# Gated cross-attention layer with a sampled feed-forward matrix, operands split in halves

A Trainium2 kernel in raw Bass, and a series of changes to it. Each change is traced through the code, then its result is given.

A prologue projects the context to values and then walks the list VISITS: TensorE projects the context to keys, folds Wq into the keys and Wo into the values, and works through pairs of PSUM banks in the order ROUND, while ScalarE and VectorE take the results out as high and low halves. Power-of-two scales come from bounds gathered in columns of red, where each bound has a fixed number of parts and a semaphore parts_ready that counts them. The main loop then runs over NT tiles of 128 rows: normalisation of x, a DMA transpose, scores, a softmax with its maximum, the value product, and a gated feed-forward whose matrix is picked from logits and u. GpSimd does small constants and splits, and the sync queue issues the loads, transposes and stores. All ordering between the engines and the DMAs is by explicit semaphores.

## The inputs

The reference program's inputs, by name, type and shape:

~~~text
x: float32 [4, 2048, 512]
ctx_768: float32 [4, 77, 384]
g_xattn: float32 [1]
g_ffn: float32 [1]
L0_xattn_Wq: float32 [512, 1024]
L0_xattn_Wk: float32 [384, 1024]
L0_xattn_Wv: float32 [384, 1024]
L0_xattn_Wo: float32 [1024, 512]
L0_xattn_bo: float32 [512]
L0_ffn_W: float32 [8, 512, 512]
L0_ffn_b: float32 [8, 512]
L0_ffn_logits: float32 [8]
L0_ffn_u: float32 [8]
~~~

## The kernel

This version passes the check below. Parts that the changes do not touch are left out, as marked.

~~~python
from contextlib import ExitStack
import concourse.bass as bass
from concourse import mybir
ALU = mybir.AluOpType
ACT = mybir.ActivationFunctionType
AX = mybir.AxisListType
F32 = mybir.dt.float32
F16 = mybir.dt.float16
U32 = mybir.dt.uint32
P = 128
HEADS = 16
DH = 64
EPS = 1e-5
FOLD_BITS = 7
XN_BITS = 8
PROB_BITS = 14
WF_BITS = 12
FLOOR = 1e-15
def flamingo_layer(nc, x, ctx_in, g_xattn, g_ffn, wq, wk, wv, wo, bo, ffn_w, ffn_b, logits, u, out):
    B, SQ, D = x.shape
    _, J, CD = ctx_in.shape
    ID = HEADS * DH
    HJ = HEADS * J
    NOPS = ffn_w.shape[0]
    KT = D // P
    CT = CD // P
    HP = ID // P
    BJ = B * J
    JS = J - 1
    HS = HEADS * JS
    BS = B * JS
    NQ = SQ // P
    NC = -(-HJ // P)
    PW = 2 * J
    CORE = DH
    REST = J - CORE
    MAIN = HEADS * CORE // P
    BODY = (NC - 1) * P
    TAIL = HJ - BODY
    TH = TAIL // 2
    LOW = NC * P
    KEYS = 2 * NC * P
    SIDE = 4 * P
    FOURS = HP // 2
    assert BODY == (MAIN + 1) * P and TAIL % 2 == 0 and TAIL + TH <= P
    HB = 512 // J
    BANKS = [(h, min(h + HB, HEADS)) for h in range(0, HEADS, HB)]
    NT = B * NQ
    RING = 2 * B
    FIRST = 6
    LOOPS = (NT - 2 - FIRST) // RING
    HD = D // 2
    PAIRS = NT // 2 - 1
    PRODUCTS = 7
    assert B == 4 and D == 512 and len(BANKS) == 3 and (NT - 2 - FIRST) % RING == 0
    with ExitStack() as stack:
        def sb(name, shape, dt=F32):
            return stack.enter_context(nc.sbuf_tensor(name, shape, dt))
        def sem(name):
            return stack.enter_context(nc.semaphore(name))
# ... lines 61 to 66 left out
        A_WORDS = B * HJ
# ... lines 68 to 84 left out
        MAIN_WORDS = B * 2 * MAIN * D // 2
# ... lines 86 to 91 left out
        def at(start, words):
            return work[:, start:start + words]
# ... lines 94 to 139 left out
        pick_area = sb("pick_area", [P, 88])
        pick, pick_idx = pick_area[0:1, 0:80], pick_area[0:1, 80:88].bitcast(U32)
        cst = sb("cst", [P, 32])
        stats = sb("stats", [P, 64])
        red = sb("red", [P, 64])
        VV, WO, KK, WQ, WF = range(5)
        FROM = [0, 6, 11, 16, 19]
        PARTS = [5, 4, 4, 2, 1]
        amax, top, pow2, rcp = red[:, 24:29], red[:, 29:34], red[:, 34:39], red[:, 39:44]
        scale_v, scale_q, scale_f, back_o = red[:, 44:45], red[:, 45:46], red[:, 46:47], red[:, 47:48]
        def part_of(m, n):
            return red[:, FROM[m] + n:FROM[m] + n + 1]
        def parts_of(m):
            return red[:, FROM[m]:FROM[m] + PARTS[m] + 1]
# ... lines 154 to 162 left out
        banks = stack.enter_context(nc.psum_tensor("banks", [P, 8, 512], F32))
        S_BANKS = 4
# ... lines 165 to 213 left out
        def tile(o, m, lag):
            return o + (m + lag) // RING, (m + lag) % RING
        def valid(o):
            return not isinstance(o, int) or 0 <= o < NT // RING
        def nth(o, m, per=1):
            return o * (RING * per) + m * per
        def nth_pair(o, m, per=1):
            return o * (RING // 2 * per) + m // 2 * per
        def number(o, m):
            return o * RING + m if isinstance(o, int) else None
        def is_tile(o, m, *n):
            return number(o, m) in n
        def positive(o, m, back):
            return not isinstance(o, int) or o * RING + m - back >= 0
# ... lines 228 to 231 left out
        GROUPS = 4
# ... lines 233 to 245 left out
        AS_LOADED, AS_SUMMED = (0, 1, 6), (4, 3, 2, 5)
# ... lines 247 to 250 left out
        PIECES = [(0, 2), (2, 3)]
        EARLY = BANKS[1][1] * CORE // P
        def turned_early(o, m):
            return is_tile(o, m, 0, NT - 1)
# ... lines 255 to 273 left out
        UNITS = KT * HP
        VALUES = B * FOURS
        ROUND = [0, 4, 6, 2]
        STAGED_VALUES = [3, 6, 9, 12, 14]
        STAGED_KEYS = [3, 7, 11, 15, 19, 23, 30]
        V_GROUPS = [(0, 2), (2, 4), (4, 6), (6, 7), (7, 8)]
        PROJECT, REMAINDER, VALUE, SPREAD, TURN, KEY, PASS = range(7)
        VISITS = [(PROJECT, 0), (PROJECT, 1), (PROJECT, 2), (REMAINDER, 0), (VALUE, 0), (PROJECT, 3), (REMAINDER, 1), (VALUE, 1),
                  (SPREAD, 0), (TURN, 0), (REMAINDER, 2), (VALUE, 2), (REMAINDER, 3), (KEY, 0), (KEY, 1), (VALUE, 3), (TURN, 1),
                  (PASS, 0), (KEY, 2), (KEY, 3), (VALUE, 4), (PASS, 1), (KEY, 4), (KEY, 5), (VALUE, 5), (TURN, 2), (KEY, 6), (KEY, 7), (VALUE, 6),
                  (KEY, 8), (KEY, 9), (VALUE, 7), (TURN, 3), (KEY, 10), (KEY, 11), (VALUE, 8), (KEY, 12), (KEY, 13), (VALUE, 9),
                  (KEY, 14), (KEY, 15)]
        for n in range(10, VALUES):
            VISITS += [(VALUE, n)] + [(KEY, v) for v in (16 + (n - 10) * 8 // 6, 17 + (n - 10) * 8 // 6) if v < 16 + (n - 9) * 8 // 6]
        VISITS += [(KEY, v) for v in range(UNITS - HP, UNITS)]
# ... lines 289 to 292 left out
        def pair_of(kind, n=0):
            return ROUND[place_of(kind, n) % len(ROUND)]
# ... lines 295 to 297 left out
        LAST_FOLDED = (1, 2, 3, 0)
# ... lines 299 to 304 left out
        def key_staged(v):
            return v in STAGED_KEYS
        def key_staged_before(v):
            return sum(key_staged(n) for n in range(v))
        def highs_after(n):
# ... lines 310 to 337 left out
        def _(sp):
            for n in range(2):
                half = slice(n * B // 2, (n + 1) * B // 2)
                sp.dma_start(ctx_raw[:, half, :], ctx_in[half, :, :].rearrange("b j n -> j b n")).then_inc(ctx_loaded[n], 16)
            for k in range(CT):
                sp.dma_start(wv_raw[:, k, :], wv[k * P:(k + 1) * P, :]).then_inc(wv_loaded[k], 16)
            sp.dma_start(pick[0:1, 0:NOPS], logits.rearrange("(a n) -> a n", a=1)).then_inc(small_loaded, 16)
            sp.dma_start(pick[0:1, 8:8 + NOPS], u.rearrange("(a n) -> a n", a=1)).then_inc(small_loaded, 16)
            for n, gate in enumerate((g_xattn, g_ffn)):
                sp.dma_start(gate_in[:, n:n + 1], gate.rearrange("(a n) -> a n", a=1).to_broadcast([P, 1])).then_inc(gates_loaded, 16)
            sp.dma_start(room_b, bo.rearrange("(a n) -> a n", a=1).to_broadcast([P, D])).then_inc(bo_loaded, 16)
            for n in range(4):
                rows = slice(n * HP // 4, (n + 1) * HP // 4)
                sp.dma_start(wo_raw[:, rows, :], wo.rearrange("(h p) n -> p h n", p=P)[:, rows, :]).then_inc(wo_loaded[n], 16)
            for n in range(2):
                cols = slice(n * ID // 2, (n + 1) * ID // 2)
                sp.dma_start(wk_raw[:, :, cols], wk.rearrange("(k p) n -> p k n", p=P)[:, :, cols]).then_inc(wk_loaded[n], 16)
            sp.wait_ge(idx_ready, 1)
            op = sp.value_load(pick_idx[0:1, 0:1], min_val=0, max_val=NOPS - 1)
            sp.dma_start(wf_raw, ffn_w[bass.ds(op, 1), :, :].rearrange("o (k p) n -> p (o k) n", p=P)).then_inc(wf_loaded, 16)
            for n in range(2):
                rows = slice(n * KT // 2, (n + 1) * KT // 2)
                sp.dma_start(wq_raw[:, rows, :], wq.rearrange("(k p) n -> p k n", p=P)[:, rows, :]).then_inc(wq_loaded[n], 16)
            sp.dma_start(xr[:, 0, :], x[0, 0:P, :]).then_inc(x_loaded[0], 16)
            def due(semaphore, count):
                sp.wait_ge(semaphore, count)
                sp.sem_inc(turn_due, 1)
            def turn_x(o1, m1):
                due(x_lo, nth(o1, m1) + 1)
                if positive(o1, m1, 1) and not is_tile(o1, m1, 1):
                    due(s_done, nth(o1, m1, len(BANKS)))
                sp.dma_start_transpose(xT_place(o1, m1).rearrange("p s k n -> p (s k) n"),
                                       xs.rearrange("p s n -> p (s n)")).then_inc(xT_turned, 16)
            def load_x(ol, ml):
# ... lines 372 to 375 left out
                batch, rows = rows_of(ol, ml)
                sp.dma_start(xr[:, ml, :], x[batch, rows, :]).then_inc(x_loaded[ml], 16)
            def turn_group(g, last=False):
                sp.dma_start_transpose(group_place(g).rearrange("p s j k n -> p (s j k) n"),
                                       group_stage(g, last).rearrange("p s n -> p (s n)")).then_inc(last_turned if last else x2T_turned, 16)
            sp.wait_ge(pads_set, 1)
            for t in range(KT):
                sp.wait_ge(side_lo, 4 * (t + 1))
                sp.dma_start_transpose(vw_side[:, t].rearrange("p b c n -> p (b c) n"),
                                       sides[:, t].rearrange("p b n -> p (b n)")).then_inc(side_turned, 16)
            sp.wait_ge(bo_ready, 3)
            sp.wait_ge(side_turned, 16 * KT)
            for b in range(B):
                for s in range(2):
                    sp.dma_start(vw_side[TAIL + TH:TAIL + TH + 1, :, b, 2 * s + 1, :],
                                 bo_split[0:1, s, :].rearrange("p (t n) -> p t n", t=KT)).then_inc(bo_set, 16)
            sp.wait_ge(v_folded, 4 * VALUES)
            sp.dma_start(xr[:, 1, :], x[1, 0:P, :]).then_inc(x_loaded[1], 16)
            sp.wait_ge(bo_set, 16 * 2 * B)
            turn_x(0, 0)
            sp.wait_ge(v_stage_lo, len(STAGED_VALUES))
            sp.wait_ge(side_lo, 4 * KT)
            sp.dma_start(wf_raw, ffn_w[bass.ds(op, 1), :, :].rearrange("o (k p) n -> p (o k) n", p=P)).then_inc(wf_again, 16)
            sp.wait_ge(k_stage_lo, key_staged_before(UNITS))
            turn_x(0, 1)
            def step(o, m):
                o1, m1 = tile(o, m, 1)
                if m % 2 == 0:
                    ended = tile(o, m, -6)
                    if valid(ended[0]) and paired(*ended) and not is_tile(o, m, NT):
                        store_pair(*ended)
# ... lines 407 to 437 left out
                if is_tile(o, m, NT - 1):
                    sp.wait_ge(s_done, len(BANKS) * NT)
                    sp.dma_start(corner_raw, ffn_w[bass.ds(op, 1), 0:HD, HD:D].rearrange("o (k p) n -> p (o k) n", p=P)).then_inc(corner_loaded, 16)
                if valid(o):
                    turned = probs_place(o, m)
                    early = turned_early(o, m)
                    if not positive(o, m, 1):
                        sp.wait_ge(pad_zeroed, 2)
                    elif not early:
                        due(o_done, nth(o, m))
                    if is_tile(o, m, 1):
                        sp.dma_start(bias, ffn_b[bass.ds(op, 1), :].to_broadcast([P, D])).then_inc(bias_loaded, 16)
                    if early:
                        for s, half_ready in enumerate((p_hi, p_lo)):
                            due(half_ready, nth(o, m, 4) + 2)
# ... lines 453 to 467 left out
            def store_pair(o, m):
                sp.wait_ge(f_added, nth_pair(o, m, PRODUCTS) + PRODUCTS)
                for half in range(2):
                    batch, rows = rows_of(o, m + half)
                    sp.dma_start(out[batch, rows, :], xr[:, m + half, :]).then_inc(out_stored[m + half], 16)
            def turn_lone(n):
                place, stage = lone_turned[n - 2 * PAIRS], lone_stage[n - 2 * PAIRS]
# ... lines 475 to 478 left out
            def store_lone(n):
                o, m = tile(0, 0, n)
                batch, rows = rows_of(o, m)
                if n == NT - 1:
                    for half in range(2):
                        cols = slice(half * HD, (half + 1) * HD)
                        sp.wait_ge(out_ready, 2 * (n - 2 * PAIRS) + half + 1)
                        sp.dma_start(out[batch, rows, cols], xr[:, m, cols]).then_inc(out_stored[m], 16)
                else:
                    sp.wait_ge(out_ready, 2 * (n - 2 * PAIRS) + 2)
                    sp.dma_start(out[batch, rows, :], xr[:, m, :]).then_inc(out_stored[m], 16)
            steps(sp, step)
            for r in range(RING):
                sp.wait_ge(out_stored[r], 16 * (NT // RING) + (16 if r == (NT - 1) % RING else 0))
        @block.gpsimd
        def _(pool):
            nc.gpsimd.memset(ident, 0.0).then_inc(ident_zero, 1)
            pool.wait_ge(ident_zero, 1)
            nc.gpsimd.affine_select(out=ident, in_=ident, compare_op=ALU.not_equal, fill=1.0, base=0,
                                    pattern=[[-1, P]], channel_multiplier=1).then_inc(ident_ready, 1)
            nc.gpsimd.memset(red[:, 0:24], FLOOR).then_inc(floor_set, 1)
            nc.gpsimd.memset(neg_half, -0.5).then_inc(consts_set, 1)
            nc.gpsimd.memset(eps, EPS).then_inc(consts_set, 1)
            nc.gpsimd.memset(neg_one, -1.0).then_inc(consts_set, 1)
            pool.wait_ge(consts_set, 3)
            def x_scale(q1, b1):
                pool.wait_ge(x_var, nth(q1, b1) + 1)
                nc.gpsimd.tensor_tensor(ve1, mv1[:, 1:2], eps, ALU.add).then_inc(ve1_ready, 1)
                nc.gpsimd.tensor_tensor(nmean1, mv1[:, 0:1], neg_one, ALU.mult).then_inc(ve1_ready, 1)
                pool.wait_ge(ve1_ready, nth(q1, b1, 2) + 2)
                nc.gpsimd.tensor_tensor(rstd1, ve1, neg_half, ALU.pow).then_inc(x_rstd, 1)
                pool.wait_ge(x_rstd, nth(q1, b1, 2) + 1)
                nc.gpsimd.tensor_tensor(nm1, nmean1, rstd1, ALU.mult).then_inc(x_rstd, 1)
            for b in range(B):
                keys = ctxT[:, :, b * J:(b + 1) * J]
                pool.wait_ge(ctxT_copied, b + 1)
                nc.gpsimd.tensor_tensor(ctxT_from_last[:, :, b * JS:(b + 1) * JS], keys[:, :, 0:JS], keys[:, :, JS:J].to_broadcast([P, CT, JS]),
                                        ALU.subtract).then_inc(ctxT_shifted, 1)
            nc.gpsimd.memset(sides.rearrange("p t b (s n) -> p (t b s) n", s=2)[:, :, 2 * P - (P - TAIL - TH):2 * P], 0.0).then_inc(pads_set, 1)
            def side_split(t):
# ... lines 519 to 521 left out
                pool.wait_ge(side_hi, t + 1)
                nc.gpsimd.tensor_tensor(side[:, :, 2 * P:3 * P], value[:, :, 0:P], side[:, :, 0:P], ALU.subtract).then_inc(side_lo, 1)
                for n, at in enumerate((P + TAIL, 3 * P + TAIL)):
                    half = slice(P + n * TH, P + (n + 1) * TH)
                    nc.gpsimd.tensor_tensor(side[:, :, at:at + TH], value[:, :, half], side[:, :, half], ALU.subtract).then_inc(side_lo, 1)
                nc.gpsimd.tensor_copy(side[:, :, 3 * P:3 * P + TAIL], side[:, :, P:P + TAIL]).then_inc(side_lo, 1)
            def value_split(n):
# ... lines 529 to 606 left out
        def _(act):
# ... lines 608 to 612 left out
            act.wait_ge(pick_step, 2)
            nc.scalar.activation(pick[0:1, 24:32], pick[0:1, 16:24], ACT.Exp, accum_out=pick[0:1, 32:33]).then_inc(pick_step, 1)
            act.wait_ge(pick_step, 3)
            nc.scalar.activation(pick[0:1, 33:34], pick[0:1, 32:33], ACT.Ln).then_inc(pick_step, 1)
            nc.scalar.activation(pick[0:1, 40:48], pick[0:1, 8:16], ACT.Ln).then_inc(pick_step, 1)
            act.wait_ge(pick_step, 5)
            nc.scalar.activation(pick[0:1, 48:56], pick[0:1, 40:48], ACT.Ln, scale=-1.0).then_inc(pick_step, 1)
            act.wait_ge(gates_loaded, 32)
            nc.scalar.activation(gates, gate_in, ACT.Tanh).then_inc(gate_ready, 1)
            def x_normalized(o1, m1):
                act.wait_ge(x_rstd, nth(o1, m1, 2) + 2)
                if not is_tile(o1, m1, 0, 1):
                    act.wait_ge(xT_turned, nth(o1, m1, 16))
                    act.wait_ge(p_lo, nth(o1, m1, 4) - 4)
                nc.scalar.activation(xn_place(o1, m1), xr[:, m1, :], ACT.Identity, bias=nm1, scale=rstd1).then_inc(xn_ready, 1)
            def x_high(o1, m1):
                act.wait_ge(xn_ready, nth(o1, m1) + 1)
# ... lines 630 to 632 left out
            for h0, h1 in V_GROUPS:
                act.wait_ge(v_done, h1)
                nc.scalar.copy(vT[:, h0:h1, :], banks[:, h0:h1, 0:BJ]).then_inc(v_copied, 1)
            def copy_k(n):
                act.wait_ge(k_done, 2 * n + 2)
                nc.scalar.copy(kT[:, 2 * n:2 * n + 2, :],
                               banks[:, pair_of(PROJECT, n):pair_of(PROJECT, n) + 2, 0:BS]).then_inc(k_copied, 1)
            copy_k(0)
            act.wait_ge(scale_v_ready, 1)
            act.wait_ge(v_copied, len(V_GROUPS))
            nc.scalar.activation(vT[:, 5:HP, :], vT[:, 5:HP, :], ACT.Copy, scale=scale_v).then_inc(v_scaled_end, 1)
            def side_copied(t):
                act.wait_ge(side_done, 2 * (t + 1))
                if t == 0:
                    act.wait_ge(parts_ready[WF], 1)
                if t >= 2:
                    act.wait_ge(side_lo, 4 * (t - 1))
                for e in range(2):
                    place = side_stage[t % 2].rearrange("p b (i e m) -> p b i e m", i=FOURS, e=2)[:, :, :, e, :]
                    value = banks[:, pair_of(REMAINDER, t) + e, 0:B * HP * REST].rearrange("p (b i m) -> p b i m", b=B, i=FOURS)
                    nc.scalar.copy(place, value).then_inc(side_staged, 1)
            def value_high(n):
                first = pair_of(VALUE, n)
                act.wait_ge(v_folded, 4 * (n + 1))
                if n >= VALUES - FOURS:
                    act.wait_ge(side_turned, 16 * KT)
                if staged(n):
                    m = staged_before(n)
                    if m == 1:
                        act.wait_ge(side_lo, 4 * KT)
                    if m >= 2:
                        act.wait_ge(v_stage_lo, m - 1)
                    nc.scalar.copy(v_stage[m % 2], banks[:, first:first + 2, :]).then_inc(v_staged, 1)
                else:
                    nc.scalar.copy(value_chunks(n, 0), banks[:, first:first + 2, :]).then_inc(vw_hi, 1)
            def key_high(v):
                k, h = key_unit(v)
                first = pair_of(KEY, v)
                act.wait_ge(a_done, 2 * (v + 1))
                if key_staged(v):
                    n = key_staged_before(v)
                    if n >= 2:
                        act.wait_ge(k_stage_lo, n - 1)
                    nc.scalar.copy(k_stage[n % 2], banks[:, first:first + 2, 0:BS]).then_inc(k_staged, 1)
                else:
                    nc.scalar.copy(pair_of_heads(k, 0, h), pair_banks(first)).then_inc(a_hi, 1)
            def copy_q(n):
                first = pair_of(TURN, n)
                act.wait_ge(wqT_done, 2 * n + 2)
                act.wait_ge(scale_q_ready, 1)
                nc.scalar.activation(wqT[:, 2 * n:2 * n + 2, :], banks[:, first:first + 2, :], ACT.Copy, scale=scale_q).then_inc(wqT_copied[n % 2], 1)
            for kind, n in VISITS:
                if kind == PROJECT and n > 0:
                    copy_k(n)
                if kind == REMAINDER:
                    side_copied(n)
                if kind == VALUE:
                    value_high(n)
                if kind == KEY:
                    key_high(n)
                if kind == TURN and n % 2 == 1:
# ... lines 694 to 699 left out
            def exponentials(o, m, k):
                h0, h1 = BANKS[k]
                act.wait_ge(nmx_ready, nth(o, m, len(BANKS)) + k + 1)
                o1, m1 = tile(o, m, 1)
                if k == 2 and valid(o1):
                    act.wait_ge(x_lo, nth(o1, m1) + 1)
                for h in range(h0, h1):
                    place = place_of_head(h)
                    nc.scalar.activation(probs_of(place, place + 1), s_heads(m, k)[:, h - h0, :], ACT.Exp,
                                         bias=nmx[:, h:h + 1], scale=exp_scale, accum_out=sums[:, place:place + 1]).then_inc(exp_done, 1)
            def probs_high(o, m, n):
                h0, h1 = heads_of(PIECES[n])
# ... lines 712 to 761 left out
            def step(o, m):
                o1, m1 = tile(o, m, 1)
                pair = tile(o, m, -4 if m % 2 == 0 else -3)
                grouped = valid(pair[0]) and paired(*pair)
                if is_tile(o, m, NT + 1):
                    lone_high(NT - 1)
                if valid(o1):
                    x_normalized(o1, m1)
                    x_high(o1, m1)
                if grouped:
                    group_high_of(*pair, 2 if m % 2 == 0 else 0)
                if is_tile(o, m, 0):
                    weights_high(AS_LOADED[:2])
                if valid(o):
                    exponentials(o, m, 0)
                    exponentials(o, m, 1)
                if is_tile(o, m, 2):
                    act.wait_ge(bias_loaded, 16)
                    act.wait_ge(gate_ready, 1)
                    nc.scalar.activation(bias, bias, ACT.Copy, scale=gates[:, 1:2]).then_inc(bias_ready, 1)
                if grouped:
                    if is_tile(o, m, NT):
                        corner_high()
                    group_high_of(*pair, 3 if m % 2 == 0 else 1)
                    if is_tile(o, m, NT):
                        lone_high(NT - 2)
                if valid(o):
                    exponentials(o, m, 2)
                    probs_high(o, m, 0)
                    probs_high(o, m, 1)
                    act.wait_ge(p_hi, nth(o, m, 4) + 4)
                    nc.scalar.copy(ps.rearrange("p (s n) -> p s n", s=2)[:, :, HJ:HJ + TH],
                                   ps[:, BODY:HJ].rearrange("p (s n) -> p s n", s=2)).then_inc(p_tail, 1)
                if is_tile(o, m, 0):
                    weights_high(AS_LOADED[2:])
                if is_tile(o, m, 1):
                    weights_high(AS_SUMMED)
            steps(act, step)
        @block.vector
        def _(dve):
# ... lines 802 to 814 left out
            def part(m, n, data):
                return nc.vector.tensor_reduce(part_of(m, n), data, AX.XY, ALU.max, apply_absolute_value=True).then_inc(parts_ready[m], 1)
            def largest(m):
                dve.wait_ge(parts_ready[m], PARTS[m])
                nc.vector.reduce_max(amax[:, m:m + 1], parts_of(m), AX.X).then_inc(amax_ready[m], 1)
            def power_of_two(m, bank, at=0):
                dve.wait_ge(amax_spread[m], 1)
                nc.vector.reduce_max(top[:, m:m + 1], banks[:, bank, at:at + P], AX.X).then_inc(pow_step[m], 1)
                dve.wait_ge(pow_step[m], 1)
                nc.vector.tensor_scalar(pow2[:, m:m + 1].bitcast(U32), top[:, m:m + 1].bitcast(U32), 0x7F800000, None,
                                        ALU.bitwise_and).then_inc(pow_step[m], 1)
                dve.wait_ge(pow_step[m], 2)
                nc.vector.reciprocal(rcp[:, m:m + 1], pow2[:, m:m + 1]).then_inc(pow_step[m], 1)
            def x_moments(o1, m1):
                dve.wait_ge(x_loaded[m1], o1 * 16 + 16)
                nc.vector.bn_stats(bn1, xr[:, m1, :]).then_inc(x_stats, 1)
            def x_variance():
                nc.vector.bn_aggr(mv1, bn1).then_inc(x_var, 1)
            def x_low(o1, m1):
                dve.wait_ge(x_hi, nth(o1, m1) + 1)
                low(xs[:, 1, :], xn_place(o1, m1), 2.0 ** XN_BITS, xs[:, 0, :]).then_inc(x_lo, 1)
            def value_part(n):
                dve.wait_ge(v_copied, n + 1)
                part(VV, n, vT[:, V_GROUPS[n][0]:V_GROUPS[n][1], :])
            def key_part(n):
                dve.wait_ge(k_copied, n + 1)
                part(KK, n, kT[:, 2 * n:2 * n + 2, :])
            dve.wait_ge(floor_set, 1)
            for n in range(4):
                dve.wait_ge(wo_loaded[n], 16)
                part(WO, n, wo_raw[:, n * HP // 4:(n + 1) * HP // 4, :])
            largest(WO)
            dve.wait_ge(bo_loaded, 16)
            nc.vector.tensor_reduce(bo_scale, room_b, AX.X, ALU.max, apply_absolute_value=True).then_inc(bo_parts, 1)
            dve.wait_ge(bo_parts, 1)
            nc.vector.tensor_scalar(bo_scale, bo_scale, FLOOR, None, ALU.max).then_inc(bo_parts, 1)
            dve.wait_ge(bo_parts, 2)
            nc.vector.tensor_scalar(bo_scale.bitcast(U32), bo_scale.bitcast(U32), 0x7F800000, None, ALU.bitwise_and).then_inc(bo_parts, 1)
            dve.wait_ge(bo_parts, 3)
            nc.vector.reciprocal(rcp_bo, bo_scale).then_inc(bo_parts, 1)
            value_part(0)
            value_part(1)
            value_part(2)
            power_of_two(WO, 2)
            value_part(3)
            value_part(4)
            largest(VV)
            power_of_two(VV, 3)
            dve.wait_ge(pow_step[WO], 3)
            dve.wait_ge(pow_step[VV], 3)
            nc.vector.scalar_tensor_tensor(out=scale_v, in0=rcp[:, VV:VV + 1], scalar=2.0 ** FOLD_BITS, in1=rcp[:, WO:WO + 1],
                                           op0=ALU.mult, op1=ALU.mult).then_inc(bo_parts, 1)
            dve.wait_ge(bo_parts, 5)
            nc.vector.tensor_scalar(rcp_bo, rcp_bo, 2.0 ** PROB_BITS, scale_v, ALU.mult, ALU.min).then_inc(bo_parts, 1)
            dve.wait_ge(bo_parts, 6)
            nc.vector.tensor_copy(scale_v, rcp_bo).then_inc(scale_v_ready, 1)
            dve.wait_ge(scale_v_ready, 1)
            for h0, h1 in ((0, 1), (1, 2), (2, 5)):
                nc.vector.tensor_scalar(vT[:, h0:h1, :], vT[:, h0:h1, :], scale_v, None, ALU.mult).then_inc(v_scaled, 1)
            def value_low(n):
                if staged(n):
                    return
                first = pair_of(VALUE, n)
                dve.wait_ge(vw_hi, highs_after(n))
                nc.vector.tensor_tensor(value_chunks(n, 1), banks[:, first:first + 2, :], value_chunks(n, 0), ALU.subtract).then_inc(vw_lo, 1)
            def key_low(v):
                if key_staged(v):
# ... lines 882 to 884 left out
                if v in (UNITS - HP, UNITS - HP + 1):
                    first = pair_of(KEY, v)
                    nc.vector.memset(banks[:, first:first + 2, HB * JS:HB * J], 0.0).then_inc(last_zeroed, 1)
                nc.vector.tensor_tensor(pair_of_heads(k, 1, h), pair_banks(pair_of(KEY, v)), pair_of_heads(k, 0, h),
                                        ALU.subtract).then_inc(a_lo, 1)
            def copy_q(n):
                first = pair_of(TURN, n)
                dve.wait_ge(wqT_done, 2 * n + 2)
                dve.wait_ge(scale_q_ready, 1)
                nc.vector.tensor_scalar(wqT[:, 2 * n:2 * n + 2, :], banks[:, first:first + 2, :], scale_q, None, ALU.mult).then_inc(wqT_copied[0], 1)
            def scales():
                back = 2.0 ** -FOLD_BITS
                nc.vector.tensor_scalar(scale_f, rcp[:, WF:WF + 1], 2.0 ** WF_BITS, None, ALU.mult).then_inc(scale_f_ready, 1)
                nc.vector.scalar_tensor_tensor(out=exp_scale, in0=pow2[:, KK:KK + 1], scalar=back * 2.0 ** -XN_BITS * DH ** -0.5,
                                               in1=pow2[:, WQ:WQ + 1], op0=ALU.mult, op1=ALU.mult).then_inc(exp_scale_ready, 1)
                nc.vector.reciprocal(back_o, scale_v).then_inc(o_scale_ready, 1)
                dve.wait_ge(gate_ready, 1)
                nc.vector.scalar_tensor_tensor(out=f_scale, in0=pow2[:, WF:WF + 1], scalar=2.0 ** (-WF_BITS - XN_BITS),
                                               in1=gates[:, 1:2], op0=ALU.mult, op1=ALU.mult).then_inc(f_scale_ready, 1)
                dve.wait_ge(exp_scale_ready, 1)
                nc.vector.tensor_scalar(nexp_scale, exp_scale, -1.0, None, ALU.mult).then_inc(exp_scale_ready, 1)
                dve.wait_ge(o_scale_ready, 1)
                nc.vector.scalar_tensor_tensor(out=o_scale, in0=back_o, scalar=2.0 ** -PROB_BITS, in1=gates[:, 0:1],
                                               op0=ALU.mult, op1=ALU.mult).then_inc(o_scale_ready, 1)
            dve.wait_ge(wf_loaded, 16)
            part(WF, 0, wf_raw)
            largest(WF)
            key_part(0)
            key_part(1)
            nc.vector.tensor_scalar(room_b, room_b, scale_v, None, ALU.mult).then_inc(bo_ready, 1)
            dve.wait_ge(bo_ready, 1)
            nc.vector.tensor_copy(bo_split[0:1, 0, :], room_b[0:1, :]).then_inc(bo_ready, 1)
            dve.wait_ge(bo_ready, 2)
            nc.vector.tensor_tensor(bo_split[0:1, 1, :], room_b[0:1, :], bo_split[0:1, 0, :], ALU.subtract).then_inc(bo_ready, 1)
            for kind, n in VISITS:
                if kind == VALUE:
                    value_low(n)
                if kind == KEY:
                    key_low(n)
                if kind == TURN and n % 2 == 0:
                    copy_q(n)
                if kind == PROJECT and n >= 2:
                    key_part(n)
                if (kind, n) == (PROJECT, 2):
                    for half in range(2):
                        dve.wait_ge(wq_loaded[half], 16)
                        part(WQ, half, wq_raw[:, half * KT // 2:(half + 1) * KT // 2, :])
                    largest(WQ)
                if (kind, n) == (PROJECT, 3):
                    largest(KK)
                if kind == SPREAD:
                    first = pair_of(SPREAD)
                    power_of_two(KK, first)
                    power_of_two(WQ, first + 1)
                    dve.wait_ge(pow_step[KK], 3)
                    dve.wait_ge(pow_step[WQ], 3)
                    nc.vector.scalar_tensor_tensor(out=scale_q, in0=rcp[:, KK:KK + 1], scalar=2.0 ** FOLD_BITS, in1=rcp[:, WQ:WQ + 1],
                                                   op0=ALU.mult, op1=ALU.mult).then_inc(scale_q_ready, 1)
                    power_of_two(WF, first, P)
                if (kind, n) == (PROJECT, 3):
                    x_moments(0, 0)
                    dve.wait_ge(x_stats, 1)
                    x_variance()
                if (kind, n) == (KEY, 1):
                    x_low(0, 0)
                if (kind, n) == (KEY, 12):
                    scales()
                if (kind, n) == (KEY, 24):
                    x_moments(0, 1)
                if (kind, n) == (KEY, 25):
                    dve.wait_ge(x_stats, 2)
                    x_variance()
            NB = len(BANKS)
            def maxima(o, m, k):
# ... lines 959 to 961 left out
                dve.wait_ge(mx_ready, nth(o, m, NB) + k + 1)
                nc.vector.tensor_scalar(nmx[:, h0:h1], mx[:, h0:h1], nexp_scale, None, ALU.mult).then_inc(nmx_ready, 1)
            def softmax(o, m, n):
                h0, h1 = heads_of(PIECES[n])
# ... lines 966 to 968 left out
                dve.wait_ge(rsum_ready, nth(o, m, 2) + n + 1)
                nc.vector.tensor_tensor(values, values, factors.unsqueeze(2).to_broadcast([P, h1 - h0, J]), ALU.mult).then_inc(p_ready, 1)
            def probs_low(o, m, n):
                h0, h1 = heads_of(PIECES[n])
# ... lines 973 to 1131 left out
        def _(pe):
            def split_products(ps, lhs, rhs, first, last, onto=False):
                for n, (l, r) in enumerate(((0, 0), (0, 1), (1, 0))):
                    mm = nc.tensor.matmul(ps, lhs(l), rhs(r), start=first and n == 0, stop=last and n == 2, skip_group_check=onto)
                return mm
            def spread(m, bank, at=0):
                pe.wait_ge(amax_ready[m], 1)
                nc.tensor.transpose(banks[:, bank, at:at + P], amax[:, m:m + 1].to_broadcast([P, P]), ident).then_inc(amax_spread[m], 1)
            def keep_running(count, bank=HP - 1):
                for _ in range(count):
                    nc.tensor.transpose(banks[:, bank, 0:P], ident, ident)
            pe.wait_ge(ident_ready, 1)
            keep_running(18)
            for b in range(B):
                pe.wait_ge(ctx_loaded[b // (B // 2)], 16)
                for k in range(CT):
                    mm = nc.tensor.transpose(banks[:, b, k * J:(k + 1) * J], ctx_raw[:, b, k * P:(k + 1) * P], ident[0:J, 0:J])
                mm.then_inc(ctxT_done, 1)
            keep_running(8)
            pe.wait_ge(ctxT_copied, B)
            for k in range(CT):
                pe.wait_ge(wv_loaded[k], 16)
                for h in range(HP):
                    mm = nc.tensor.matmul(banks[:, h, 0:BJ], wv_raw[:, k, h * P:(h + 1) * P], ctxT[:, k, :],
                                          start=k == 0, stop=k == CT - 1)
                    if k == CT - 1:
                        mm.then_inc(v_done, 1)
            def keys_of(h):
                if h == 0:
                    pe.wait_ge(ctxT_shifted, B)
                if h % (HP // 2) == 0:
                    pe.wait_ge(wk_loaded[h // (HP // 2)], 16)
                for k in range(CT):
                    mm = nc.tensor.matmul(banks[:, pair_of(PROJECT, h // 2) + h % 2, 0:BS], wk_raw[:, k, h * P:(h + 1) * P], ctxT_from_last[:, k, :],
                                          start=k == 0, stop=k == CT - 1)
                mm.then_inc(k_done, 1)
# ... lines 1168 to 1213 left out
            def value_unit(n):
                b, four = n // FOURS, n % FOURS
                first = pair_of(VALUE, n)
                for a in range(2):
                    for e in range(2):
                        rows, h = slice(DH * e, DH * e + DH), 2 * four + a
                        nc.tensor.matmul(banks[CORE * a:CORE * (a + 1), first + e, :], vT[rows, h, b * J:b * J + CORE], wo_raw[rows, h, :],
                                         start=True, stop=True).then_inc(v_folded, 1)
            def key_fold(v):
                k, h = key_unit(v)
                for e in range(2):
                    rows = slice(DH * e, DH * e + DH)
                    nc.tensor.matmul(banks[:, pair_of(KEY, v) + e, 0:BS], wqT[rows, h, k * P:(k + 1) * P], kT[rows, h, :],
                                     start=True, stop=True).then_inc(a_done, 1)
            for place, (kind, n) in enumerate(VISITS):
                if kind == PASS:
                    continue
                if kind == PROJECT and n == 0:
                    pe.wait_ge(v_copied, 2)
                    spread(WO, 2)
                taken_before(place)
                if kind == PROJECT:
                    keys_of(2 * n)
                    keys_of(2 * n + 1)
                if (kind, n) == (PROJECT, 0):
                    spread(VV, 3)
                if (kind, n) == (REMAINDER, 0):
                    pe.wait_ge(v_scaled, 3)
                    pe.wait_ge(v_scaled_end, 1)
                if kind == REMAINDER:
                    remainder(n)
# ... lines 1245 to 1256 left out
            def bank_folded(n):
                taken = max(v for v in range(UNITS) if pair_of(KEY, v) == n // 2 * 2)
                pe.wait_ge(a_lo, key_highs_after(max(taken, UNITS - HP - 1)))
                pe.wait_ge(k_stage_lo, key_staged_before(UNITS - HP))
                pe.wait_ge(k_staged, key_staged_before(taken + 1))
            def heads_folded(n):
                needed = UNITS - HP + (2, 5, 7)[n]
# ... lines 1264 to 1288 left out
            def attention(o, m):
                b, turned, early = m % B, probs_place(o, m), turned_early(o, m)
                turns = 16 if is_tile(o, m, 0) else 32
                if early:
                    pe.wait_ge(pT_parts[0], turns)
                else:
                    pe.wait_ge(pT_turned, nth(o, m, 16) + 16)
                if positive(o, m, 1):
                    pe.wait_ge(x2_ready, nth(o, m))
                else:
                    all_folded()
                    pe.wait_ge(vw_lo, highs_after(VALUES - 1))
                    pe.wait_ge(v_stage_lo, len(STAGED_VALUES))
                    pe.wait_ge(side_turned, 16 * KT)
                    pe.wait_ge(bo_set, 16 * 2 * B)
                def values_of(s, ch):
                    return vw[:, b, s, ch, :] if ch < MAIN else vw_side[:, :, b, 2 * s, :]
                if early:
                    for ch in range(EARLY):
                        for s in range(2):
                            nc.tensor.matmul(o_ps, turned[:, ch, :], values_of(s, ch), start=(ch, s) == (0, 0), stop=False)
                    pe.wait_ge(pT_parts[1], turns)
                    for ch in range(EARLY):
                        nc.tensor.matmul(o_ps, turned[:, NC + ch, :], values_of(0, ch), start=False, stop=False)
                    pe.wait_ge(pT_parts[2], turns)
                    for ch in range(EARLY, NC - 1):
                        for s in range(2):
                            nc.tensor.matmul(o_ps, turned[:, ch, :], values_of(s, ch), start=False, stop=False)
                    pe.wait_ge(pT_turned, nth(o, m, 16) + 16)
                    for ch in range(EARLY, NC - 1):
                        nc.tensor.matmul(o_ps, turned[:, NC + ch, :], values_of(0, ch), start=False, stop=False)
                else:
                    for ch in range(NC - 1):
                        split_products(o_ps, lambda s: turned[:, s * NC + ch, :], lambda s: values_of(s, ch), ch == 0, False)
                rows = TAIL + TH + 1
                for s in range(2):
                    mm = nc.tensor.matmul(o_ps, turned[0:rows, s * NC + NC - 1, :], vw_side[0:rows, :, b, 2 * s + 1, :],
                                          start=False, stop=s == 1)
                mm.then_inc(o_done, 1)
            def product(o, m, i):
                pair = nth_pair(o, m, PRODUCTS)
                place = (chain, side_sum, chain, cross, chain, cross, chain)[i]
                start = i in (0, 1, 3)
                ends = is_tile(o, m, NT - 4)
                if ends and i in (1, 3):
                    pe.wait_ge(f_added, pair - PRODUCTS + 6)
                    pe.wait_ge(x2T_turned, nth_pair(o, m, 16 * GROUPS) + (16 if i == 1 else 32))
                if i == 0:
                    if not positive(o, m, 2):
                        pe.wait_ge(wf_lo, PRODUCTS)
                    else:
                        pe.wait_ge(f_added, pair)
                    pe.wait_ge(x2T_turned, nth_pair(o, m, 16 * GROUPS) + 16)
                if i == 2:
                    pe.wait_ge(x2T_turned, nth_pair(o, m, 16 * GROUPS) + 48)
                if i == 4:
                    if ends:
                        pe.wait_ge(last_turned, 16)
                    else:
                        pe.wait_ge(x2T_turned, nth_pair(o, m, 16 * GROUPS) + 64)
                if i in (2, 4, 5, 6):
                    pe.wait_ge(f_added, pair + {2: 1, 4: 4 if ends else 3, 5: 4, 6: 5}[i])
                x2 = operand(i)
                for k in range(2):
                    mm = split_products(place, lambda s: x2[:, s, k, :], lambda s: wf_split[:, i, s, k, :], start and k == 0, k == 1, i in (2, 4, 5, 6))
                mm.then_inc(f_done, 1)
# ... lines 1355 to 1381 left out
            def step(o, m):
                if is_tile(o, m, NT):
                    last_steps()
                if is_tile(o, m, NT, NT + 1):
                    return
                even = m % 2 == 0
                op, mp = tile(o, m, -1)
                begun = tile(o, m, -4 if even else -5)
                multiplied = valid(begun[0]) and paired(*begun)
                if valid(o):
                    scores(o, m)
                if multiplied:
                    product(*begun, 0 if even else 4)
                    product(*begun, 1 if even else 5)
                if valid(op):
                    attention(op, mp)
                if multiplied and even:
                    product(*begun, 2)
                    product(*begun, 3)
                if multiplied and not even:
                    product(*begun, 6)
            steps(pe, step)
_INS = ["x", "ctx_768", "g_xattn", "g_ffn", "L0_xattn_Wq", "L0_xattn_Wk", "L0_xattn_Wv", "L0_xattn_Wo", "L0_xattn_bo",
        "L0_ffn_W", "L0_ffn_b", "L0_ffn_logits", "L0_ffn_u"]
def kernel(**inputs):
# ... lines 1407 to 1412 left out
    for name in _INS:
        a = np.ascontiguousarray(inputs[name])
        arrays[f"in_{name}"] = a
        args.append(nc.dram_tensor(f"in_{name}", a.shape, mb.dt.from_np(a.dtype), kind="ExternalInput").ap())
    shape = inputs["x"].shape
    args.append(nc.dram_tensor("out_0", shape, mb.dt.float32, kind="ExternalOutput").ap())
# ... lines 1419 to 1422 left out
~~~

## The check

Each version is built for the chip and then run in the instruction-level simulator with its race detector on. The run must end, and the outputs must be finite and agree with the reference within bounds. A version can fail by a data race (a PSUM bank conflict among them), a semaphore race, a deadlock, NaN or inf, wrong values, a read of memory that it has not written, or a refusal by the build. The simulator fills memory that was never written with NaN and refuses most reads of bytes that still belong to an earlier tile.

## Change 1, to the kernel above

~~~diff
--- before.py
+++ after.py
@@ -143,8 +143,8 @@
         stats = sb("stats", [P, 64])
         red = sb("red", [P, 64])
         VV, WO, KK, WQ, WF = range(5)
-        FROM = [0, 6, 11, 16, 19]
-        PARTS = [5, 4, 4, 2, 1]
+        FROM = [0, 6, 11, 16, 20]
+        PARTS = [5, 4, 4, 3, 1]
         amax, top, pow2, rcp = red[:, 24:29], red[:, 29:34], red[:, 34:39], red[:, 39:44]
         scale_v, scale_q, scale_f, back_o = red[:, 44:45], red[:, 45:46], red[:, 46:47], red[:, 47:48]
         def part_of(m, n):
@@ -278,8 +278,8 @@
         STAGED_KEYS = [3, 7, 11, 15, 19, 23, 30]
         V_GROUPS = [(0, 2), (2, 4), (4, 6), (6, 7), (7, 8)]
         PROJECT, REMAINDER, VALUE, SPREAD, TURN, KEY, PASS = range(7)
-        VISITS = [(PROJECT, 0), (PROJECT, 1), (PROJECT, 2), (REMAINDER, 0), (VALUE, 0), (PROJECT, 3), (REMAINDER, 1), (VALUE, 1),
-                  (SPREAD, 0), (TURN, 0), (REMAINDER, 2), (VALUE, 2), (REMAINDER, 3), (KEY, 0), (KEY, 1), (VALUE, 3), (TURN, 1),
+        VISITS = [(PROJECT, 0), (PROJECT, 1), (PROJECT, 2), (PROJECT, 3), (REMAINDER, 0), (SPREAD, 0), (TURN, 0), (VALUE, 0),
+                  (REMAINDER, 1), (KEY, 0), (KEY, 1), (VALUE, 1), (REMAINDER, 2), (TURN, 1), (VALUE, 2), (REMAINDER, 3), (VALUE, 3),
                   (PASS, 0), (KEY, 2), (KEY, 3), (VALUE, 4), (PASS, 1), (KEY, 4), (KEY, 5), (VALUE, 5), (TURN, 2), (KEY, 6), (KEY, 7), (VALUE, 6),
                   (KEY, 8), (KEY, 9), (VALUE, 7), (TURN, 3), (KEY, 10), (KEY, 11), (VALUE, 8), (KEY, 12), (KEY, 13), (VALUE, 9),
                   (KEY, 14), (KEY, 15)]
@@ -637,7 +637,14 @@
                 act.wait_ge(k_done, 2 * n + 2)
                 nc.scalar.copy(kT[:, 2 * n:2 * n + 2, :],
                                banks[:, pair_of(PROJECT, n):pair_of(PROJECT, n) + 2, 0:BS]).then_inc(k_copied, 1)
+            def query_bounds():
+                act.wait_ge(floor_set, 1)
+                act.wait_ge(wq_loaded[0], 16)
+                act.wait_ge(v_done, HP)
+                for k in range(KT // 2):
+                    nc.scalar.activation(wv_raw[:, k, :], wq_raw[:, k, :], ACT.Abs, accum_out=part_of(WQ, 1 + k)).then_inc(parts_ready[WQ], 1)
             copy_k(0)
+            copy_k(1)
             act.wait_ge(scale_v_ready, 1)
             act.wait_ge(v_copied, len(V_GROUPS))
             nc.scalar.activation(vT[:, 5:HP, :], vT[:, 5:HP, :], ACT.Copy, scale=scale_v).then_inc(v_scaled_end, 1)
@@ -682,8 +689,10 @@
                 act.wait_ge(scale_q_ready, 1)
                 nc.scalar.activation(wqT[:, 2 * n:2 * n + 2, :], banks[:, first:first + 2, :], ACT.Copy, scale=scale_q).then_inc(wqT_copied[n % 2], 1)
             for kind, n in VISITS:
-                if kind == PROJECT and n > 0:
+                if kind == PROJECT and n > 1:
                     copy_k(n)
+                if (kind, n) == (PROJECT, 2):
+                    query_bounds()
                 if kind == REMAINDER:
                     side_copied(n)
                 if kind == VALUE:
@@ -859,6 +868,10 @@
             value_part(3)
             value_part(4)
             largest(VV)
+            dve.wait_ge(wf_loaded, 16)
+            part(WF, 0, wf_raw)
+            largest(WF)
+            key_part(0)
             power_of_two(VV, 3)
             dve.wait_ge(pow_step[WO], 3)
             dve.wait_ge(pow_step[VV], 3)
@@ -906,16 +919,13 @@
                 dve.wait_ge(o_scale_ready, 1)
                 nc.vector.scalar_tensor_tensor(out=o_scale, in0=back_o, scalar=2.0 ** -PROB_BITS, in1=gates[:, 0:1],
                                                op0=ALU.mult, op1=ALU.mult).then_inc(o_scale_ready, 1)
-            dve.wait_ge(wf_loaded, 16)
-            part(WF, 0, wf_raw)
-            largest(WF)
-            key_part(0)
             key_part(1)
-            nc.vector.tensor_scalar(room_b, room_b, scale_v, None, ALU.mult).then_inc(bo_ready, 1)
-            dve.wait_ge(bo_ready, 1)
-            nc.vector.tensor_copy(bo_split[0:1, 0, :], room_b[0:1, :]).then_inc(bo_ready, 1)
-            dve.wait_ge(bo_ready, 2)
-            nc.vector.tensor_tensor(bo_split[0:1, 1, :], room_b[0:1, :], bo_split[0:1, 0, :], ALU.subtract).then_inc(bo_ready, 1)
+            def bias_split():
+                nc.vector.tensor_scalar(room_b, room_b, scale_v, None, ALU.mult).then_inc(bo_ready, 1)
+                dve.wait_ge(bo_ready, 1)
+                nc.vector.tensor_copy(bo_split[0:1, 0, :], room_b[0:1, :]).then_inc(bo_ready, 1)
+                dve.wait_ge(bo_ready, 2)
+                nc.vector.tensor_tensor(bo_split[0:1, 1, :], room_b[0:1, :], bo_split[0:1, 0, :], ALU.subtract).then_inc(bo_ready, 1)
             for kind, n in VISITS:
                 if kind == VALUE:
                     value_low(n)
@@ -945,7 +955,7 @@
                     x_moments(0, 0)
                     dve.wait_ge(x_stats, 1)
                     x_variance()
-                if (kind, n) == (KEY, 1):
+                if (kind, n) == (VALUE, 3):
                     x_low(0, 0)
                 if (kind, n) == (KEY, 12):
                     scales()
@@ -1140,6 +1150,10 @@
             def keep_running(count, bank=HP - 1):
                 for _ in range(count):
                     nc.tensor.transpose(banks[:, bank, 0:P], ident, ident)
+            def keep_warm(count, bank=HP - 1):
+                folded = a_split[0][:, 0, 0, :]
+                for _ in range(count):
+                    nc.tensor.matmul(banks[:, bank, :], folded[:, 0:P], folded[:, 0:512], start=True, stop=True)
             pe.wait_ge(ident_ready, 1)
             keep_running(18)
             for b in range(B):
@@ -1235,7 +1249,7 @@
                 if kind == PROJECT:
                     keys_of(2 * n)
                     keys_of(2 * n + 1)
-                if (kind, n) == (PROJECT, 0):
+                if (kind, n) == (PROJECT, 1):
                     spread(VV, 3)
                 if (kind, n) == (REMAINDER, 0):
                     pe.wait_ge(v_scaled, 3)
@@ -1394,6 +1408,8 @@
                     product(*begun, 0 if even else 4)
                     product(*begun, 1 if even else 5)
                 if valid(op):
+                    if is_tile(op, mp, 1):
+                        keep_warm(9)
                     attention(op, mp)
                 if multiplied and even:
                     product(*begun, 2)
~~~

The change reorders VISITS, adds query_bounds on ScalarE with a third WQ part, moves WF and key parts earlier, wraps the bo_split work in bias_split, and adds keep_warm matmuls. Two things are to be checked: whether each WQ column of red has one ordered writer before largest(WQ) reads it, and whether bo_ready still reaches the 3 that the sync queue waits for.

Part `n` of bound `m` is column `FROM[m] + n` of `red`, so the parts of WQ start at column 16. ScalarE's `query_bounds` runs k = 0 and 1 and writes `part_of(WQ, 1 + k)`, columns 17 and 18. VectorE keeps `for half in range(2):` and writes `part(WQ, half, ...)`, columns 16 and 17. At visit (PROJECT, 2) VectorE has waited for `k_copied` 3, which `copy_k(2)` raises just before ScalarE enters `query_bounds`, and then for `wq_loaded[1]`. Neither covers the activation on column 17, so that column has two unordered writers. `parts_ready[WQ]` also gets 4 increments against the 3 that `largest(WQ)` waits for.

The three `bo_ready` increments now sit inside `def bias_split():`, a name that the diff introduces and never calls. `sp.wait_ge(bo_ready, 3)` would park for good. This second fault is met later: the wait lies behind `side_lo` 16, and a deadlock shows only once every queue has stopped, while the writes of column 17 meet at VectorE's third visit. The version fails by a data race on `red`.

Verdict: it fails with a data race.

Result: the version failed with a data race.

~~~text
RaceCondition: Single-core race (core 0)
WRITE(red) without proper synchronization with prior op WRITE(red) which is Activation instruction #19, but this WRITE is only synchronized with Activation instructions through #18.
Prior Instruction I-1242 : ACT Activation wait:S[v_done]>=8 out=[dt.float32@fold_area_set+4928:[[19712, 128], [1, 1024]], dt.float32@red_set+17:[[64, 128], [1, 1]]] in=[dt.float32@fold_area_set+14784:[[19712, 128], [1, 1024]], 0, 1, 0] func=ActivationFunctionType.Abs  update:S[parts_ready3]++1
Current Instruction I-2347 : DVE TensorReduce wait:S[wq_loaded1]>=16 out=[dt.float32@red_set+17:[[64, 128], [1, 1]]] in=[dt.float32@fold_area_set+16832:[[19712, 128], [1024, 2], [1, 1024]]] op=AluOpType.max axis=AxisListType.XY apply_absolute_value=True  update:S[parts_ready3]++1
~~~

## Change 2, to the kernel above

This one passes the check and is taken as given; a later change starts from it.

~~~diff
--- before.py
+++ after.py
@@ -1140,6 +1140,10 @@
             def keep_running(count, bank=HP - 1):
                 for _ in range(count):
                     nc.tensor.transpose(banks[:, bank, 0:P], ident, ident)
+            def keep_warm(count, bank=HP - 1):
+                folded = a_split[0][:, 0, 0, :]
+                for _ in range(count):
+                    nc.tensor.matmul(banks[:, bank, :], folded[:, 0:P], folded[:, 0:512], start=True, stop=True)
             pe.wait_ge(ident_ready, 1)
             keep_running(18)
             for b in range(B):
~~~

## Change 3, to the kernel above

~~~diff
--- before.py
+++ after.py
@@ -343,8 +343,6 @@
                 sp.dma_start(wv_raw[:, k, :], wv[k * P:(k + 1) * P, :]).then_inc(wv_loaded[k], 16)
             sp.dma_start(pick[0:1, 0:NOPS], logits.rearrange("(a n) -> a n", a=1)).then_inc(small_loaded, 16)
             sp.dma_start(pick[0:1, 8:8 + NOPS], u.rearrange("(a n) -> a n", a=1)).then_inc(small_loaded, 16)
-            for n, gate in enumerate((g_xattn, g_ffn)):
-                sp.dma_start(gate_in[:, n:n + 1], gate.rearrange("(a n) -> a n", a=1).to_broadcast([P, 1])).then_inc(gates_loaded, 16)
             sp.dma_start(room_b, bo.rearrange("(a n) -> a n", a=1).to_broadcast([P, D])).then_inc(bo_loaded, 16)
             for n in range(4):
                 rows = slice(n * HP // 4, (n + 1) * HP // 4)
@@ -496,6 +494,8 @@
             pool.wait_ge(ident_zero, 1)
             nc.gpsimd.affine_select(out=ident, in_=ident, compare_op=ALU.not_equal, fill=1.0, base=0,
                                     pattern=[[-1, P]], channel_multiplier=1).then_inc(ident_ready, 1)
+            pool.dma_start(gate_in[:, 0:1], g_xattn.rearrange("(a n) -> a n", a=1).to_broadcast([P, 1])).then_inc(gates_loaded, 16)
+            pool.dma_start(gate_in[:, 1:2], g_ffn.rearrange("(a n) -> a n", a=1).to_broadcast([P, 1])).then_inc(gates_loaded, 16)
             nc.gpsimd.memset(red[:, 0:24], FLOOR).then_inc(floor_set, 1)
             nc.gpsimd.memset(neg_half, -0.5).then_inc(consts_set, 1)
             nc.gpsimd.memset(eps, EPS).then_inc(consts_set, 1)
~~~

The change moves the two loads of gate_in from the sync queue to the GpSimd queue, after the affine_select that builds ident. Two things are to be checked: whether gates_loaded reaches 32 only once both columns of gate_in have landed, ahead of the Tanh, and whether the bytes of gate_in have no other user from the new point of issue until that read.

The two GpSimd loads each carry `.then_inc(gates_loaded, 16)`, and the diff removes the sync loop that carried the same increments, so the total is 32. ScalarE runs the Tanh behind `act.wait_ge(gates_loaded, 32)`. The DMA page of the Trainium skill says that only the full 16 of a load means that all its data landed. With exactly two loads on the semaphore, 32 needs both in full, one per column. GpSimd reaches them behind `pool.wait_ge(ident_zero, 1)`, which its own memset raises, so ScalarE's wait closes no circle.

In the passing kernel the loads stand on the sync queue behind other `dma_start` lines and no wait at all. The only other access to these bytes in this kernel is the Tanh, which stands behind `gates_loaded`. The new loads write the same two columns and end at the same semaphore, and as the old ones stood behind no wait, the new ones can start at no moment earlier than was open to the old ones. The memsets of `red`, `neg_half`, `eps` and `neg_one` that now follow them had no order against the old loads either. The bytes stay undisturbed until the Tanh reads them.

Verdict: it passes the check.

Result: the version passed the check.

## Change 4, on top of change 2

This one passes the check and is taken as given; later changes start from it.

~~~diff
--- before.py
+++ after.py
@@ -143,8 +143,8 @@
         stats = sb("stats", [P, 64])
         red = sb("red", [P, 64])
         VV, WO, KK, WQ, WF = range(5)
-        FROM = [0, 6, 11, 16, 19]
-        PARTS = [5, 4, 4, 2, 1]
+        FROM = [0, 6, 11, 16, 20]
+        PARTS = [5, 4, 4, 3, 1]
         amax, top, pow2, rcp = red[:, 24:29], red[:, 29:34], red[:, 34:39], red[:, 39:44]
         scale_v, scale_q, scale_f, back_o = red[:, 44:45], red[:, 45:46], red[:, 46:47], red[:, 47:48]
         def part_of(m, n):
@@ -637,7 +637,14 @@
                 act.wait_ge(k_done, 2 * n + 2)
                 nc.scalar.copy(kT[:, 2 * n:2 * n + 2, :],
                                banks[:, pair_of(PROJECT, n):pair_of(PROJECT, n) + 2, 0:BS]).then_inc(k_copied, 1)
+            def query_bounds():
+                act.wait_ge(floor_set, 1)
+                act.wait_ge(wq_loaded[0], 16)
+                act.wait_ge(v_done, HP)
+                for k in range(KT // 2):
+                    nc.scalar.activation(wv_raw[:, k, :], wq_raw[:, k, :], ACT.Abs, accum_out=part_of(WQ, 1 + k)).then_inc(parts_ready[WQ], 1)
             copy_k(0)
+            copy_k(1)
             act.wait_ge(scale_v_ready, 1)
             act.wait_ge(v_copied, len(V_GROUPS))
             nc.scalar.activation(vT[:, 5:HP, :], vT[:, 5:HP, :], ACT.Copy, scale=scale_v).then_inc(v_scaled_end, 1)
@@ -682,8 +689,10 @@
                 act.wait_ge(scale_q_ready, 1)
                 nc.scalar.activation(wqT[:, 2 * n:2 * n + 2, :], banks[:, first:first + 2, :], ACT.Copy, scale=scale_q).then_inc(wqT_copied[n % 2], 1)
             for kind, n in VISITS:
-                if kind == PROJECT and n > 0:
+                if kind == PROJECT and n > 1:
                     copy_k(n)
+                if (kind, n) == (PROJECT, 2):
+                    query_bounds()
                 if kind == REMAINDER:
                     side_copied(n)
                 if kind == VALUE:
@@ -859,6 +868,10 @@
             value_part(3)
             value_part(4)
             largest(VV)
+            dve.wait_ge(wf_loaded, 16)
+            part(WF, 0, wf_raw)
+            largest(WF)
+            key_part(0)
             power_of_two(VV, 3)
             dve.wait_ge(pow_step[WO], 3)
             dve.wait_ge(pow_step[VV], 3)
@@ -906,16 +919,13 @@
                 dve.wait_ge(o_scale_ready, 1)
                 nc.vector.scalar_tensor_tensor(out=o_scale, in0=back_o, scalar=2.0 ** -PROB_BITS, in1=gates[:, 0:1],
                                                op0=ALU.mult, op1=ALU.mult).then_inc(o_scale_ready, 1)
-            dve.wait_ge(wf_loaded, 16)
-            part(WF, 0, wf_raw)
-            largest(WF)
-            key_part(0)
             key_part(1)
-            nc.vector.tensor_scalar(room_b, room_b, scale_v, None, ALU.mult).then_inc(bo_ready, 1)
-            dve.wait_ge(bo_ready, 1)
-            nc.vector.tensor_copy(bo_split[0:1, 0, :], room_b[0:1, :]).then_inc(bo_ready, 1)
-            dve.wait_ge(bo_ready, 2)
-            nc.vector.tensor_tensor(bo_split[0:1, 1, :], room_b[0:1, :], bo_split[0:1, 0, :], ALU.subtract).then_inc(bo_ready, 1)
+            def bias_split():
+                nc.vector.tensor_scalar(room_b, room_b, scale_v, None, ALU.mult).then_inc(bo_ready, 1)
+                dve.wait_ge(bo_ready, 1)
+                nc.vector.tensor_copy(bo_split[0:1, 0, :], room_b[0:1, :]).then_inc(bo_ready, 1)
+                dve.wait_ge(bo_ready, 2)
+                nc.vector.tensor_tensor(bo_split[0:1, 1, :], room_b[0:1, :], bo_split[0:1, 0, :], ALU.subtract).then_inc(bo_ready, 1)
             for kind, n in VISITS:
                 if kind == VALUE:
                     value_low(n)
@@ -926,9 +936,8 @@
                 if kind == PROJECT and n >= 2:
                     key_part(n)
                 if (kind, n) == (PROJECT, 2):
-                    for half in range(2):
-                        dve.wait_ge(wq_loaded[half], 16)
-                        part(WQ, half, wq_raw[:, half * KT // 2:(half + 1) * KT // 2, :])
+                    dve.wait_ge(wq_loaded[1], 16)
+                    part(WQ, 0, wq_raw[:, KT // 2:KT, :])
                     largest(WQ)
                 if (kind, n) == (PROJECT, 3):
                     largest(KK)
@@ -941,11 +950,12 @@
                     nc.vector.scalar_tensor_tensor(out=scale_q, in0=rcp[:, KK:KK + 1], scalar=2.0 ** FOLD_BITS, in1=rcp[:, WQ:WQ + 1],
                                                    op0=ALU.mult, op1=ALU.mult).then_inc(scale_q_ready, 1)
                     power_of_two(WF, first, P)
-                if (kind, n) == (PROJECT, 3):
+                if (kind, n) == (VALUE, 0):
+                    bias_split()
                     x_moments(0, 0)
                     dve.wait_ge(x_stats, 1)
                     x_variance()
-                if (kind, n) == (KEY, 1):
+                if (kind, n) == (VALUE, 3):
                     x_low(0, 0)
                 if (kind, n) == (KEY, 12):
                     scales()
@@ -1239,7 +1249,7 @@
                 if kind == PROJECT:
                     keys_of(2 * n)
                     keys_of(2 * n + 1)
-                if (kind, n) == (PROJECT, 0):
+                if (kind, n) == (PROJECT, 1):
                     spread(VV, 3)
                 if (kind, n) == (REMAINDER, 0):
                     pe.wait_ge(v_scaled, 3)
@@ -1398,6 +1408,8 @@
                     product(*begun, 0 if even else 4)
                     product(*begun, 1 if even else 5)
                 if valid(op):
+                    if is_tile(op, mp, 1):
+                        keep_warm(9)
                     attention(op, mp)
                 if multiplied and even:
                     product(*begun, 2)
~~~

## Change 5, on top of change 4

~~~diff
--- before.py
+++ after.py
@@ -278,8 +278,8 @@
         STAGED_KEYS = [3, 7, 11, 15, 19, 23, 30]
         V_GROUPS = [(0, 2), (2, 4), (4, 6), (6, 7), (7, 8)]
         PROJECT, REMAINDER, VALUE, SPREAD, TURN, KEY, PASS = range(7)
-        VISITS = [(PROJECT, 0), (PROJECT, 1), (PROJECT, 2), (REMAINDER, 0), (VALUE, 0), (PROJECT, 3), (REMAINDER, 1), (VALUE, 1),
-                  (SPREAD, 0), (TURN, 0), (REMAINDER, 2), (VALUE, 2), (REMAINDER, 3), (KEY, 0), (KEY, 1), (VALUE, 3), (TURN, 1),
+        VISITS = [(PROJECT, 0), (PROJECT, 1), (PROJECT, 2), (PROJECT, 3), (REMAINDER, 0), (SPREAD, 0), (TURN, 0), (VALUE, 0),
+                  (REMAINDER, 1), (KEY, 0), (KEY, 1), (VALUE, 1), (REMAINDER, 2), (TURN, 1), (VALUE, 2), (REMAINDER, 3), (VALUE, 3),
                   (PASS, 0), (KEY, 2), (KEY, 3), (VALUE, 4), (PASS, 1), (KEY, 4), (KEY, 5), (VALUE, 5), (TURN, 2), (KEY, 6), (KEY, 7), (VALUE, 6),
                   (KEY, 8), (KEY, 9), (VALUE, 7), (TURN, 3), (KEY, 10), (KEY, 11), (VALUE, 8), (KEY, 12), (KEY, 13), (VALUE, 9),
                   (KEY, 14), (KEY, 15)]
@@ -642,7 +642,7 @@
                 act.wait_ge(wq_loaded[0], 16)
                 act.wait_ge(v_done, HP)
                 for k in range(KT // 2):
-                    nc.scalar.activation(wv_raw[:, k, :], wq_raw[:, k, :], ACT.Abs, accum_out=part_of(WQ, 1 + k)).then_inc(parts_ready[WQ], 1)
+                    nc.scalar.activation(wv_raw[:, 0, :], wq_raw[:, k, :], ACT.Abs, accum_out=part_of(WQ, 1 + k)).then_inc(parts_ready[WQ], 1)
             copy_k(0)
             copy_k(1)
             act.wait_ge(scale_v_ready, 1)
~~~

The change reorders the early VISITS so that all four PROJECT visits come first, and has both query_bounds activations write wv_raw[:, 0, :]. Two things are to be checked: whether the spread results in banks 2 and 3 have been read before the visit now given that pair overwrites them, and whether the two writes to wv_raw[:, 0, :] are ordered as the race detector requires.

`spread(WO, 2)` fills bank 2 at (PROJECT, 0) and `spread(VV, 3)` fills bank 3 after the keys of (PROJECT, 1). Their readers are the first `reduce_max` of `power_of_two(WO, 2)` and of `power_of_two(VV, 3)`. The fourth visit is now (PROJECT, 3), and TensorE calls `taken_before(place)` ahead of its matmuls. What decides here does not depend on that call; it lies in ScalarE's own stream.

With KT = 4, `query_bounds` issues two activations. It waits for `floor_set`, `wq_loaded[0]` and `v_done` 8, all before the first one. Both write `wv_raw[:, 0, :]`, and no wait stands between them. The first raises `parts_ready[WQ]`, but the waiter for that is VectorE's `largest(WQ)`, not ScalarE. The ScalarE page of the Trainium skill says that back-to-back ACTIVATEs overlap, so issue order does not show that the first write has finished. The second write of the same bytes is a data race. A chip would keep correct bounds, since the sums go to separate columns, 17 and 18, and TensorE's reads of `wv_raw` ended at `v_done` 8; it is the detector's rule that is broken.

Verdict: it fails with a data race.

Result: the version failed with a data race.

~~~text
RaceCondition: Single-core race (core 0)
WRITE(fold_area) without proper synchronization with prior op WRITE(fold_area) which is Activation instruction #19, but this WRITE is only synchronized with Activation instructions through #15.
Prior Instruction I-1242 : ACT Activation wait:S[v_done]>=8 out=[dt.float32@fold_area_set+4928:[[19712, 128], [1, 1024]], dt.float32@red_set+17:[[64, 128], [1, 1]]] in=[dt.float32@fold_area_set+14784:[[19712, 128], [1, 1024]], 0, 1, 0] func=ActivationFunctionType.Abs  update:S[parts_ready3]++1
Current Instruction I-1243 : ACT Activation out=[dt.float32@fold_area_set+4928:[[19712, 128], [1, 1024]], dt.float32@red_set+18:[[64, 128], [1, 1]]] in=[dt.float32@fold_area_set+15808:[[19712, 128], [1, 1024]], 0, 1, 0] func=ActivationFunctionType.Abs  update:S[parts_ready3]++1
~~~
